# A change to a kernel

A Trainium2 kernel in Tile for eight cores. Each change is traced through the code before it is run; then its result is given, and at the end why.

## The inputs

From the reference program:

~~~python
kernel_name = 'mk_conv_preact_d2_conv_nchw256_d268d0'
~~~

The reference program's inputs, by name, type and shape, before any split over the cores:

~~~text
x: bfloat16 [32, 256, 32, 32]
L0_conv_weight: bfloat16 [256, 256, 3, 3]
L0_conv_bias: bfloat16 [256]
L1_conv_w1: bfloat16 [64, 256]
L1_conv_bn_gamma: bfloat16 [64]
L1_conv_bn_beta: bfloat16 [64]
L1_conv_bn_mean: bfloat16 [64]
L1_conv_bn_var: bfloat16 [64]
L1_conv_w2: bfloat16 [784, 64]
L1_conv_b2: bfloat16 [784]
~~~

## The kernel

This version passes the check below.

~~~python
import numpy as np
import concourse.bass as bass
from concourse import mybir
from concourse import replica_groups as RG
from concourse.libnrt import PhysicalAddress
BF = mybir.dt.bfloat16
F16 = mybir.dt.float16
F32 = mybir.dt.float32
AF = mybir.ActivationFunctionType
ALU = mybir.AluOpType
NI = 4
HW = 1024
RB, CB = 11, 4
NW = RB * CB
PS = 24
Q = 126
def input_shard_spec():
    return {"x": (("core_a", "core_b", "hbm"), None, None, None)}
def kernel(tc, ins, outs):
    nc = tc.nc
    out = outs[0]
    x = ins["x"]
    gmat = np.zeros((128, 128), np.float32)
    for c in range(128):
        gmat[c, (c // 8) * 8:(c // 8) * 8 + 8] = 1.0 / 8.0
    par = (np.arange(128) // 16) % 2
    const = np.concatenate([gmat, (par == 0)[:, None], (par == 1)[:, None], np.eye(128)], axis=1).astype(np.float32)
    const_d = nc.inline_tensor(const)
    with tc.tile_pool(name="land", bufs=1, space=bass.MemoryType.DRAM) as dpool, \
            tc.sbuf_pool(name="persist", bufs=1) as pp, \
            tc.sbuf_pool(name="work", bufs=2) as wk, \
            tc.psum_pool(name="ps_mm", bufs=2) as ps_mm, \
            tc.psum_pool(name="ps_x", bufs=1) as ps_x, \
            tc.psum_pool(name="ps_gen", bufs=4) as ps_gen, \
            tc.psum_pool(name="ps_c", bufs=1) as ps_c:
        land = [dpool.tile([8, 256, HW], BF, name=f"land{i}") for i in range(NI)]
        xt = [pp.tile([128, 2, HW], BF, name=f"x{i}") for i in range(NI)]
        with tc.collective(replica_groups=[list(range(8))], shared_outs=[l[:] for l in land], sems=NI) as cc:
            cst = pp.tile([128, 258], F32, name="cst")
            nc.sync.dma_start(out=xt[0][:], in_=x[0].rearrange("(h c) y w -> c h (y w)", h=2))
            nc.scalar.dma_start(out=cst[:], in_=const_d[:])
            wraw = [pp.tile([128, 2304], BF, name=f"wraw{i}") for i in range(2)]
            wv = ins["L0_conv_weight"]
            for oh in range(2):
                eng = nc.scalar if oh else nc.sync
                eng.dma_start(out=wraw[oh][:], in_=wv[oh * 128:(oh + 1) * 128].rearrange("o c i j -> o (c i j)"))
            for i in range(1, NI):
                nc.sync.dma_start(out=xt[i][:], in_=x[i].rearrange("(h c) y w -> c h (y w)", h=2))
            w1raw = pp.tile([128, 256], BF, name="w1raw")
            w2raw = pp.tile([98, 8, 128], BF, name="w2raw")
            b2raw = pp.tile([16, 49], BF, name="b2raw")
            cbb = pp.tile([128, 2], BF, name="cbb")
            bnb = pp.tile([128, 4], BF, name="bnb")
            with nc.allow_non_contiguous_dma(reason="small parameter loads"):
                nc.scalar.dma_start(out=cbb[:], in_=ins["L0_conv_bias"].rearrange("(h c) -> c h", h=2))
                for d in range(2):
                    nc.scalar.dma_start(out=w1raw[64 * d:64 * d + 64, :], in_=ins["L1_conv_w1"][:, :])
                    nc.scalar.dma_start(out=w2raw[:, :, 64 * d:64 * d + 64],
                                        in_=ins["L1_conv_w2"].rearrange("(t r) o -> r t o", r=98))
                    for n, nm in enumerate(("bn_gamma", "bn_beta", "bn_mean", "bn_var")):
                        nc.scalar.dma_start(out=bnb[64 * d:64 * d + 64, n:n + 1],
                                            in_=ins["L1_conv_" + nm].rearrange("(c o) -> c o", o=1))
                nc.scalar.dma_start(out=b2raw[:], in_=ins["L1_conv_b2"].rearrange("(g k) -> g k", g=16))
            gm = cst[:, 0:128]
            m0, m1 = cst[:, 128:129], cst[:, 129:130]
            eps = pp.tile([128, 1], F32, name="eps")
            nc.vector.memset(eps[:], 1e-5)
            warm = pp.tile([128, 1], F32, name="warm")
            nc.scalar.activation(warm[:], eps[:], AF.Sqrt)
            ident = pp.tile([128, 128], BF, name="ident")
            nc.vector.tensor_copy(ident[:], cst[:, 130:258])
            cbias = pp.tile([128, 2], F32, name="cbias")
            nc.vector.tensor_copy(cbias[:], cbb[:])
            apad = [pp.tile([128, 2, 34, 34], F16, name=f"apad{i}") for i in range(2)]
            zpad = [pp.tile([128, 2, CB, 39, 14], BF, name=f"zpad{i}") for i in range(2)]
            yt = [pp.tile([128, CB, 33, 8], BF, name=f"yt{i}") for i in range(2)]
            for t in apad:
                nc.gpsimd.memset(t[:], 0.0)
            for t in zpad:
                nc.gpsimd.memset(t[:], 0.0)
            for t in yt:
                nc.gpsimd.memset(t[:, :, 32, :], 0.0)
            wp = pp.tile([128, 16, 168], BF, name="wp")
            nc.gpsimd.memset(wp[:], 0.0)
            bp = pp.tile([16, 168], BF, name="bp")
            nc.gpsimd.memset(bp[:], 0.0)
            def stats(src, tag):
                st = wk.tile([128, 2, 2, 6], F32, name="st" + tag)
                mv = wk.tile([128, 2, 2], F32, name="mv" + tag)
                for h in range(2):
                    for k in range(2):
                        nc.vector.bn_stats(st[:, h, k, :], src[:, h, 512 * k:512 * k + 512])
                    nc.vector.bn_aggr(mv[:, h, :], st[:, h, :, :])
                sq = wk.tile([128, 2], F32, name="sq" + tag)
                nc.vector.tensor_tensor(sq[:], mv[:, :, 0], mv[:, :, 0], ALU.mult)
                nc.vector.tensor_tensor(mv[:, :, 1], mv[:, :, 1], sq[:], ALU.add)
                ps = ps_mm.tile([128, 512], F32, name="mm")
                nc.tensor.matmul(ps[:, 0:4], gm, mv[:].rearrange("p h s -> p (h s)"), start=True, stop=True)
                gv = wk.tile([128, 2, 2], F32, name="gv" + tag)
                nc.vector.tensor_copy(gv[:].rearrange("p h s -> p (h s)"), ps[:, 0:4])
                sc = wk.tile([128, 2, 2], F32, name="sc" + tag)
                nc.vector.tensor_tensor(sq[:], gv[:, :, 0], gv[:, :, 0], ALU.mult)
                nc.vector.tensor_tensor(sq[:], gv[:, :, 1], sq[:], ALU.subtract)
                nc.vector.tensor_scalar(sq[:], sq[:], 0.0, None, ALU.max)
                nc.scalar.activation(sq[:], sq[:], AF.Sqrt, bias=eps[:, 0:1])
                nc.vector.reciprocal(sc[:, :, 0], sq[:])
                nc.vector.scalar_tensor_tensor(sc[:, :, 1], gv[:, :, 0], -1.0, sc[:, :, 0], ALU.mult, ALU.mult)
                return sc
            wT = pp.tile([128, 2, 9, 256], F16, name="wT")
            def prep_conv_w():
                for ch in range(2):
                    for t0 in range(0, 9, 4):
                        n = min(4, 9 - t0)
                        ps = ps_gen.tile([128, 4, 256], BF, name="gen")
                        for t in range(n):
                            for oh in range(2):
                                src = wraw[oh][:].rearrange("o (c t) -> o c t", t=9)[:, ch * 128:ch * 128 + 128, t0 + t]
                                nc.tensor.transpose(ps[:, t, oh * 128:oh * 128 + 128], src, ident[:])
                        nc.vector.tensor_scalar(wT[:, ch, t0:t0 + n, :], ps[:, 0:n, :], 65504.0, -65504.0, ALU.min, ALU.max)
            w1T = pp.tile([128, 2, 128], BF, name="w1T")
            bnsc = pp.tile([128, 2], F32, name="bnsc")
            ab = pp.tile([Q, 16, PS], BF, name="ab")
            def prep_involution():
                ps = ps_gen.tile([128, 4, 256], BF, name="gen")
                for h in range(2):
                    nc.tensor.transpose(ps[:, 0, h * 128:h * 128 + 128], w1raw[:, h * 128:h * 128 + 128], ident[:])
                nc.vector.tensor_copy(w1T[:].rearrange("p h o -> p (h o)"), ps[:, 0, :])
                ps = ps_gen.tile([128, 1024], BF, name="gen")
                for t in range(8):
                    nc.tensor.transpose(ps[:, 98 * t:98 * t + 98], w2raw[:, t, :], ident[0:98, 0:98])
                nc.vector.tensor_copy(wp[:].rearrange("p g (a b) -> p g a b", b=14)[:, :, 2:9, 7:14], ps[:, 0:784].rearrange("p (g i j) -> p g i j", g=16, i=7))
                nc.vector.tensor_copy(bp[:].rearrange("p (a b) -> p a b", b=14)[:, 2:9, 7:14], b2raw[:].rearrange("g (i j) -> g i j", i=7))
                ps = ps_gen.tile([128, 512], F32, name="gen")
                for r in range(3):
                    for s in range(8):
                        nc.tensor.matmul(ps[0:Q, (r * 8 + s) * 16:(r * 8 + s) * 16 + 16],
                                         bp[:, 14 * (2 - r) + 7 - s:14 * (2 - r) + 7 - s + Q], ident[0:16, 0:16], start=True, stop=True)
                nc.vector.tensor_copy(ab[:].rearrange("p g s -> p s g"), ps[0:Q, 0:384].rearrange("p (s g) -> p s g", g=16))
                bnf = pp.tile([128, 4], F32, name="bnf")
                nc.vector.tensor_copy(bnf[:], bnb[:])
                sd = pp.tile([128, 2], F32, name="sd")
                nc.scalar.activation(sd[:, 0:1], bnf[:, 3:4], AF.Sqrt, bias=eps[:, 0:1])
                nc.vector.reciprocal(sd[:, 1:2], sd[:, 0:1])
                nc.vector.tensor_tensor(bnsc[:, 0:1], bnf[:, 0:1], sd[:, 1:2], ALU.mult)
                nc.vector.tensor_tensor(sd[:, 0:1], bnf[:, 2:3], bnsc[:, 0:1], ALU.mult)
                nc.vector.tensor_tensor(bnsc[:, 1:2], bnf[:, 1:2], sd[:, 0:1], ALU.subtract)
            def pre_stage(i):
                X = xt[i]
                sc = stats(X, "a")
                for h in range(2):
                    nc.scalar.activation(apad[i % 2][:, h, 1:33, 1:33], X[:, h, :].rearrange("p (y w) -> p y w", y=32),
                                         AF.Identity, bias=sc[:, h, 1:2], scale=sc[:, h, 0:1])
            def conv_steps(i, oh):
                X = xt[i]
                ap = apad[i % 2]
                for rh in range(2):
                    ps = ps_mm.tile([128, 512], F32, name="mm")
                    n = 0
                    for ch in range(2):
                        for t in range(9):
                            ti, tj = t // 3, t % 3
                            nc.tensor.matmul(ps[:], wT[:, ch, t, oh * 128:oh * 128 + 128],
                                             ap[:, ch, 16 * rh + ti:16 * rh + ti + 16, tj:tj + 32],
                                             start=(n == 0), stop=(n == 17))
                            n += 1
                            if n % 3 == 0 and n < 18:
                                yield
                    q = wk.tile([128, 512], F16, name="q")
                    nc.vector.tensor_scalar(q[:], ps[:], 65504.0, -65504.0, ALU.min, ALU.max)
                    xs = X[:, oh, 512 * rh:512 * rh + 512]
                    nc.vector.scalar_tensor_tensor(xs, q[:], cbias[:, oh:oh + 1], xs, ALU.add, ALU.add)
                    yield
            def gen_steps(i, h, A, xw):
                X = xt[i]
                zp = zpad[i % 2]
                y = yt[i % 2]
                if h == 0:
                    sc = stats(X, "b")
                    for hh in range(2):
                        xr = X[:, hh, :].rearrange("p (y w) -> p y w", y=32)
                        for cb in range(CB):
                            lo, hi = max(0, 8 * cb - 3), min(32, 8 * cb + 11)
                            o = zp[:, hh, cb, 3:35, lo - 8 * cb + 3:hi - 8 * cb + 3]
                            nc.vector.tensor_scalar(o, xr[:, :, lo:hi], sc[:, hh, 0:1], sc[:, hh, 1:2], ALU.mult, ALU.add)
                    for rh in range(2):
                        ps = ps_mm.tile([128, 512], F32, name="mm")
                        for hh in range(2):
                            nc.tensor.matmul(ps[:], w1T[:, hh, :], zp[:, hh, :, 3 + 16 * rh:19 + 16 * rh, 3:11],
                                             start=(hh == 0), stop=(hh == 1))
                        nc.scalar.activation(y[:, :, 16 * rh:16 * rh + 16, :], ps[:].rearrange("p (c y w) -> p c y w", c=CB, y=16),
                                             AF.Relu, bias=bnsc[:, 1:2], scale=bnsc[:, 0:1])
                    yield
                for bp2 in range(2):
                    px = ps_x.tile([128, 2, CB, 128], BF, name="px")
                    for u in range(2):
                        blk = 2 * bp2 + u
                        for cb in range(CB):
                            nc.tensor.transpose(px[0:Q, u, cb, :], zp[:, h, cb, 9 * blk:9 * blk + 9, :].rearrange("p a b -> p (a b)"), ident[:])
                    nc.vector.tensor_copy(xw[0:Q, 0, 2 * bp2:2 * bp2 + 2], px[0:Q])
                    yield
                nc.sync.dma_start(out=xw[0:84, 1, 0:4], in_=xw[42:126, 0, 0:4])
                nc.sync.dma_start(out=xw[84:126, 1, 0:3], in_=xw[0:42, 0, 1:4])
                nc.sync.dma_start(out=xw[0:42, 2, 0:3], in_=xw[84:126, 0, 0:3])
                nc.sync.dma_start(out=xw[42:126, 2, 0:3], in_=xw[0:84, 0, 1:4])
                yv = y[:].rearrange("o cb (rb r) s -> o r s rb cb", r=3)
                Af = A[:].rearrange("q g s w -> q (g s) w")
                chunks = [(k, min(11, 192 - k)) for k in range(0, 192, 11)]
                for c0 in range(0, len(chunks), 2):
                    pair = chunks[c0:c0 + 2]
                    tiles = [ps_gen.tile([128, 11, NW], F32, name="gen") for _ in pair]
                    for j in range(11):
                        for u, (k0, n) in enumerate(pair):
                            if j >= n:
                                continue
                            g, s = divmod(k0 + j, PS)
                            r, s = divmod(s, 8)
                            lo = 64 * u
                            nc.tensor.matmul(tiles[u][0:Q, j, :],
                                             wp[lo:lo + 64, 8 * h + g, 14 * (2 - r) + 7 - s:14 * (2 - r) + 7 - s + Q],
                                             yv[lo:lo + 64, r, s, :, :], start=True, stop=True)
                    for u, (k0, n) in enumerate(pair):
                        if i == NI - 1 and u == 1:
                            nc.vector.tensor_copy(Af[:, k0:k0 + n, :], tiles[u][0:Q, 0:n, :])
                        else:
                            nc.scalar.copy(Af[:, k0:k0 + n, :], tiles[u][0:Q, 0:n, :])
                    yield
            def con_steps(i, h, A, xw):
                X = xt[i]
                for r0 in range(0, RB, 2):
                    nr = min(2, RB - r0)
                    pc = ps_c.tile([128, 2, 6, 32], F32, name="pc")
                    for rb in range(r0, r0 + nr):
                        for cb in range(CB):
                            w = rb * CB + cb
                            for t in range(4):
                                o = pc[32 * t:32 * t + 32, :, 3 * (rb - r0):3 * (rb - r0) + 3, 8 * cb:8 * cb + 8]
                                l = xw[0:Q, rb % 3, rb // 3, cb, 32 * t:32 * t + 32]
                                nc.tensor.matmul(o, l, ab[:, 8 * h + 2 * t:8 * h + 2 * t + 2, :], start=True, stop=False,
                                                 tile_position=(0, 32 * t))
                            for t in range(4):
                                o = pc[32 * t:32 * t + 32, :, 3 * (rb - r0):3 * (rb - r0) + 3, 8 * cb:8 * cb + 8]
                                l = xw[0:Q, rb % 3, rb // 3, cb, 32 * t:32 * t + 32]
                                nc.tensor.matmul(o, l, A[:, 2 * t:2 * t + 2, :, w], start=False, stop=True,
                                                 tile_position=(0, 32 * t))
                    rows = min(6, 32 - 3 * r0)
                    tt = wk.tile([128, 192], F32, name="tt", bufs=3)
                    xs = X[:, h, 96 * r0:96 * r0 + 32 * rows]
                    nc.vector.scalar_tensor_tensor(tt[:, 0:32 * rows], pc[:, 0, 0:rows, :].rearrange("p r c -> p (r c)"), m0, xs, ALU.mult, ALU.add)
                    nc.vector.scalar_tensor_tensor(xs, pc[:, 1, 0:rows, :].rearrange("p r c -> p (r c)"), m1, tt[:, 0:32 * rows], ALU.mult, ALU.add)
                    yield
            def merge(*streams):
                live = [[g, n, 0] for g, n in streams if g is not None]
                while live:
                    live.sort(key=lambda e: (e[2] + 0.5) / e[1])
                    e = live[0]
                    if next(e[0], StopIteration) is StopIteration:
                        live.remove(e)
                    else:
                        e[2] += 1
            def run(f, *a):
                f(*a)
                return
                yield
            xw = [pp.tile([128, 3, 4, CB, 128], BF, name=f"xw{k}") for k in range(2)]
            for k in range(2):
                nc.gpsimd.memset(xw[k][64:128, 1, 3], 0.0)
            pre_stage(0)
            prep_conv_w()
            merge((conv_steps(0, 0), 12))
            prep_involution()
            pre_stage(1)
            merge((conv_steps(0, 1), 12))
            prev = None
            for i in range(NI):
                for h in range(2):
                    A = wk.tile([Q, 8, PS, NW], BF, name="A", bufs=3)
                    nxt = conv_steps(i + 1, h) if i + 1 < NI else None
                    pre = run(pre_stage, i + 2) if (h == 1 and i + 2 < NI) else None
                    con = con_steps(*prev) if prev else None
                    merge((gen_steps(i, h, A, xw[h]), 12), (con, 6), (nxt, 12), (pre, 1))
                    prev = (i, h, A, xw[h])
            merge((con_steps(*prev), 6))
            for arm in tc.SwitchCoreId([mybir.EngineType.Pool], n=128):
                r = arm.logical % 8
                base = arm.logical - r
                p0 = RG.logical_to_physical_core_id(base, 0)
                pa = PhysicalAddress.from_phys(p0, node_id=0)
                if r != 0:
                    mask = RG.get_dma_mask_from_physical(arm.pa.phys, p0)
                    for i in range(NI):
                        cc.remote_dma(land[i][r].rearrange("(h p) x -> p h x", h=2), xt[i][:],
                                      remote_sem=cc.sems[i], pid=pa.pnc, routing_id=pa.rid, dma_engine_mask=mask)
                else:
                    cc.wait_entry_barrier(synchronizes=[l[:] for l in land])
                    tot = sum(bin(RG.get_dma_mask_from_physical(RG.logical_to_physical_core_id(base + c, 0), p0)).count("1")
                              for c in range(1, 8))
                    ov = out.rearrange("(r i) c y w -> i r c (y w)", i=NI)
                    for i in range(NI):
                        nc.gpsimd.dma_start(ov[i, 0].rearrange("(h p) x -> p h x", h=2), xt[i][:])
                        cc.wait_inc(cc.sems[i], tot, acquire=[land[i][:]])
                        nc.gpsimd.dma_start(ov[i, 1:8], land[i][1:8])
~~~

## The check

Each version is built for the chip and then run in the instruction-level simulator with its race detector on. The run must end, and the outputs must be finite and agree with the reference within bounds. A version can fail by a data race, a semaphore race, a deadlock, NaN or inf, wrong values, a read of memory that it has not written, or a refusal by the build. The simulator fills memory that was never written with NaN and refuses most reads of bytes that still belong to an earlier tile. Tile gives a tile its slot at its first write; tiles of one tag take their slots in the order in which the code first writes them, while other ready work may be reordered; a deadlock over slots is found when the kernel is built.

## Change 1, to the kernel above

~~~diff
--- before.py
+++ after.py
@@ -2,6 +2,7 @@
 import concourse.bass as bass
 from concourse import mybir
 from concourse import replica_groups as RG
+from concourse.dve_ops import TENSOR_ADD_SAT
 from concourse.libnrt import PhysicalAddress
 BF = mybir.dt.bfloat16
 F16 = mybir.dt.float16
@@ -14,8 +15,18 @@
 NW = RB * CB
 PS = 24
 Q = 126
+FMAX = 65504.0
 def input_shard_spec():
     return {"x": (("core_a", "core_b", "hbm"), None, None, None)}
+def merge(*streams):
+    live = [[g, n, 0] for g, n in streams if g is not None]
+    while live:
+        live.sort(key=lambda e: (e[2] + 0.5) / e[1])
+        e = live[0]
+        if next(e[0], StopIteration) is StopIteration:
+            live.remove(e)
+        else:
+            e[2] += 1
 def kernel(tc, ins, outs):
     nc = tc.nc
     out = outs[0]
@@ -29,62 +40,73 @@
     with tc.tile_pool(name="land", bufs=1, space=bass.MemoryType.DRAM) as dpool, \
             tc.sbuf_pool(name="persist", bufs=1) as pp, \
             tc.sbuf_pool(name="work", bufs=2) as wk, \
-            tc.psum_pool(name="ps_mm", bufs=2) as ps_mm, \
-            tc.psum_pool(name="ps_x", bufs=1) as ps_x, \
+            tc.psum_pool(name="ps_cv", bufs=2) as ps_cv, \
             tc.psum_pool(name="ps_gen", bufs=4) as ps_gen, \
             tc.psum_pool(name="ps_c", bufs=1) as ps_c:
         land = [dpool.tile([8, 256, HW], BF, name=f"land{i}") for i in range(NI)]
         xt = [pp.tile([128, 2, HW], BF, name=f"x{i}") for i in range(NI)]
-        with tc.collective(replica_groups=[list(range(8))], shared_outs=[l[:] for l in land], sems=NI) as cc:
+        with tc.collective(replica_groups=[list(range(8))], shared_outs=[l[:] for l in land], sems=NI + 1) as cc:
+            def xload(i):
+                nc.sync.dma_start(out=xt[i][:], in_=x[i].rearrange("(h c) y w -> c h (y w)", h=2))
             cst = pp.tile([128, 258], F32, name="cst")
-            nc.sync.dma_start(out=xt[0][:], in_=x[0].rearrange("(h c) y w -> c h (y w)", h=2))
+            wpool_cm = tc.sbuf_pool(name="wload", bufs=1)
+            wpool = wpool_cm.__enter__()
+            wraw = [wpool.tile([128, 2304], BF, name=f"wraw{i}") for i in range(2)]
+            wq = [wpool.tile([128, 2304], F16, name=f"wq{i}") for i in range(2)]
+            wv = ins["L0_conv_weight"]
+            xload(0)
             nc.scalar.dma_start(out=cst[:], in_=const_d[:])
-            wraw = [pp.tile([128, 2304], BF, name=f"wraw{i}") for i in range(2)]
-            wv = ins["L0_conv_weight"]
             for oh in range(2):
-                eng = nc.scalar if oh else nc.sync
-                eng.dma_start(out=wraw[oh][:], in_=wv[oh * 128:(oh + 1) * 128].rearrange("o c i j -> o (c i j)"))
+                nc.sync.dma_start(out=wraw[oh][:], in_=wv[oh * 128:(oh + 1) * 128].rearrange("o c i j -> o (c i j)"))
             for i in range(1, NI):
-                nc.sync.dma_start(out=xt[i][:], in_=x[i].rearrange("(h c) y w -> c h (y w)", h=2))
+                xload(i)
             w1raw = pp.tile([128, 256], BF, name="w1raw")
             w2raw = pp.tile([98, 8, 128], BF, name="w2raw")
             b2raw = pp.tile([16, 49], BF, name="b2raw")
             cbb = pp.tile([128, 2], BF, name="cbb")
             bnb = pp.tile([128, 4], BF, name="bnb")
+            ae = [pp.tile([128, 2, 34, 2, 17], F16, name=f"ae{i}") for i in range(2)]
+            V = [pp.tile([128, 2, 4, 34, 16], F16, name=f"V{i}") for i in range(2)]
+            zpad = [pp.tile([128, 2, CB, 39, 14], BF, name=f"zpad{i}") for i in range(2)]
+            yt = [pp.tile([128, CB, 33, 8], BF, name=f"yt{i}") for i in range(2)]
+            wp = pp.tile([128, 16, 168], BF, name="wp")
+            bp = pp.tile([16, 168], BF, name="bp")
+            xw = [pp.tile([128, 3, 4, CB, 128], BF, name=f"xw{k}") for k in range(2)]
+            nc.gpsimd.memset(ae[0][:], 0.0)
             with nc.allow_non_contiguous_dma(reason="small parameter loads"):
-                nc.scalar.dma_start(out=cbb[:], in_=ins["L0_conv_bias"].rearrange("(h c) -> c h", h=2))
+                nc.gpsimd.dma_start(out=cbb[:], in_=ins["L0_conv_bias"].rearrange("(h c) -> c h", h=2))
                 for d in range(2):
-                    nc.scalar.dma_start(out=w1raw[64 * d:64 * d + 64, :], in_=ins["L1_conv_w1"][:, :])
-                    nc.scalar.dma_start(out=w2raw[:, :, 64 * d:64 * d + 64],
+                    nc.gpsimd.dma_start(out=w1raw[64 * d:64 * d + 64, :], in_=ins["L1_conv_w1"][:, :])
+                    nc.gpsimd.dma_start(out=w2raw[:, :, 64 * d:64 * d + 64],
                                         in_=ins["L1_conv_w2"].rearrange("(t r) o -> r t o", r=98))
                     for n, nm in enumerate(("bn_gamma", "bn_beta", "bn_mean", "bn_var")):
-                        nc.scalar.dma_start(out=bnb[64 * d:64 * d + 64, n:n + 1],
+                        nc.gpsimd.dma_start(out=bnb[64 * d:64 * d + 64, n:n + 1],
                                             in_=ins["L1_conv_" + nm].rearrange("(c o) -> c o", o=1))
-                nc.scalar.dma_start(out=b2raw[:], in_=ins["L1_conv_b2"].rearrange("(g k) -> g k", g=16))
+                nc.gpsimd.dma_start(out=b2raw[:], in_=ins["L1_conv_b2"].rearrange("(g k) -> g k", g=16))
+            nc.gpsimd.memset(wp[:], 0.0)
+            nc.gpsimd.memset(bp[:], 0.0)
+            nc.gpsimd.memset(ae[1][:], 0.0)
+            for k in range(2):
+                nc.gpsimd.memset(zpad[k][:], 0.0)
+                nc.gpsimd.memset(yt[k][:, :, 32, :], 0.0)
+                nc.gpsimd.memset(xw[k][64:128, 1, 3], 0.0)
             gm = cst[:, 0:128]
             m0, m1 = cst[:, 128:129], cst[:, 129:130]
-            eps = pp.tile([128, 1], F32, name="eps")
-            nc.vector.memset(eps[:], 1e-5)
+            idf = cst[:, 130:258]
+            eps = pp.tile([128, 2], F32, name="eps")
+            nc.vector.memset(eps[:, 0:1], 1e-5)
+            nc.vector.memset(eps[:, 1:2], 0.25e-5)
             warm = pp.tile([128, 1], F32, name="warm")
-            nc.scalar.activation(warm[:], eps[:], AF.Sqrt)
+            nc.scalar.activation(warm[:], eps[:, 0:1], AF.Sqrt)
             ident = pp.tile([128, 128], BF, name="ident")
-            nc.vector.tensor_copy(ident[:], cst[:, 130:258])
+            nc.vector.tensor_copy(ident[:], idf)
+            idq = {}
+            for v in (0.5, 0.25, -0.25):
+                idq[v] = pp.tile([128, 128], F16, name=f"idq{len(idq)}")
+                nc.vector.tensor_scalar(idq[v][:], idf, v, None, ALU.mult)
             cbias = pp.tile([128, 2], F32, name="cbias")
             nc.vector.tensor_copy(cbias[:], cbb[:])
-            apad = [pp.tile([128, 2, 34, 34], F16, name=f"apad{i}") for i in range(2)]
-            zpad = [pp.tile([128, 2, CB, 39, 14], BF, name=f"zpad{i}") for i in range(2)]
-            yt = [pp.tile([128, CB, 33, 8], BF, name=f"yt{i}") for i in range(2)]
-            for t in apad:
-                nc.gpsimd.memset(t[:], 0.0)
-            for t in zpad:
-                nc.gpsimd.memset(t[:], 0.0)
-            for t in yt:
-                nc.gpsimd.memset(t[:, :, 32, :], 0.0)
-            wp = pp.tile([128, 16, 168], BF, name="wp")
-            nc.gpsimd.memset(wp[:], 0.0)
-            bp = pp.tile([16, 168], BF, name="bp")
-            nc.gpsimd.memset(bp[:], 0.0)
-            def stats(src, tag):
+            def stats(src, tag, var_scale, eps_col):
                 st = wk.tile([128, 2, 2, 6], F32, name="st" + tag)
                 mv = wk.tile([128, 2, 2], F32, name="mv" + tag)
                 for h in range(2):
@@ -94,7 +116,7 @@
                 sq = wk.tile([128, 2], F32, name="sq" + tag)
                 nc.vector.tensor_tensor(sq[:], mv[:, :, 0], mv[:, :, 0], ALU.mult)
                 nc.vector.tensor_tensor(mv[:, :, 1], mv[:, :, 1], sq[:], ALU.add)
-                ps = ps_mm.tile([128, 512], F32, name="mm")
+                ps = ps_gen.tile([128, 512], F32, name="gen")
                 nc.tensor.matmul(ps[:, 0:4], gm, mv[:].rearrange("p h s -> p (h s)"), start=True, stop=True)
                 gv = wk.tile([128, 2, 2], F32, name="gv" + tag)
                 nc.vector.tensor_copy(gv[:].rearrange("p h s -> p (h s)"), ps[:, 0:4])
@@ -102,21 +124,31 @@
                 nc.vector.tensor_tensor(sq[:], gv[:, :, 0], gv[:, :, 0], ALU.mult)
                 nc.vector.tensor_tensor(sq[:], gv[:, :, 1], sq[:], ALU.subtract)
                 nc.vector.tensor_scalar(sq[:], sq[:], 0.0, None, ALU.max)
-                nc.scalar.activation(sq[:], sq[:], AF.Sqrt, bias=eps[:, 0:1])
+                nc.scalar.activation(sq[:], sq[:], AF.Sqrt, bias=eps[:, eps_col:eps_col + 1], scale=var_scale)
                 nc.vector.reciprocal(sc[:, :, 0], sq[:])
                 nc.vector.scalar_tensor_tensor(sc[:, :, 1], gv[:, :, 0], -1.0, sc[:, :, 0], ALU.mult, ALU.mult)
                 return sc
-            wT = pp.tile([128, 2, 9, 256], F16, name="wT")
+            U = pp.tile([128, 2, 4, 3, 256], F16, name="U")
+            TAPS = (((0, 0.5),), ((0, 0.25), (1, 0.25), (2, 0.25)), ((0, 0.25), (1, -0.25), (2, 0.25)), ((2, 0.5),))
             def prep_conv_w():
-                for ch in range(2):
-                    for t0 in range(0, 9, 4):
-                        n = min(4, 9 - t0)
-                        ps = ps_gen.tile([128, 4, 256], BF, name="gen")
-                        for t in range(n):
-                            for oh in range(2):
-                                src = wraw[oh][:].rearrange("o (c t) -> o c t", t=9)[:, ch * 128:ch * 128 + 128, t0 + t]
-                                nc.tensor.transpose(ps[:, t, oh * 128:oh * 128 + 128], src, ident[:])
-                        nc.vector.tensor_scalar(wT[:, ch, t0:t0 + n, :], ps[:, 0:n, :], 65504.0, -65504.0, ALU.min, ALU.max)
+                for oh in range(2):
+                    nc.vector.tensor_scalar(wq[oh][:], wraw[oh][:], FMAX, -FMAX, ALU.min, ALU.max)
+                combos = [(ch, k, i) for ch in range(2) for k in range(4) for i in range(3)]
+                Uf = U[:].rearrange("p a b c o -> p (a b c) o")
+                for n0 in range(0, 24, 2):
+                    ps = ps_gen.tile([128, 2, 256], F32, name="gen")
+                    for u in range(2):
+                        ch, k, i = combos[n0 + u]
+                        for oh in range(2):
+                            wvw = wq[oh][:].rearrange("o (c t) -> o c t", t=9)
+                            for m, (j, v) in enumerate(TAPS[k]):
+                                nc.tensor.matmul(ps[:, u, oh * 128:oh * 128 + 128],
+                                                 wvw[:, ch * 128:ch * 128 + 128, 3 * i + j], idq[v][:],
+                                                 start=(m == 0), stop=(m == len(TAPS[k]) - 1))
+                    if (n0 // 2) % 2:
+                        nc.vector.tensor_copy(Uf[:, n0:n0 + 2, :], ps[:])
+                    else:
+                        nc.scalar.copy(Uf[:, n0:n0 + 2, :], ps[:])
             w1T = pp.tile([128, 2, 128], BF, name="w1T")
             bnsc = pp.tile([128, 2], F32, name="bnsc")
             ab = pp.tile([Q, 16, PS], BF, name="ab")
@@ -128,13 +160,16 @@
                 ps = ps_gen.tile([128, 1024], BF, name="gen")
                 for t in range(8):
                     nc.tensor.transpose(ps[:, 98 * t:98 * t + 98], w2raw[:, t, :], ident[0:98, 0:98])
-                nc.vector.tensor_copy(wp[:].rearrange("p g (a b) -> p g a b", b=14)[:, :, 2:9, 7:14], ps[:, 0:784].rearrange("p (g i j) -> p g i j", g=16, i=7))
-                nc.vector.tensor_copy(bp[:].rearrange("p (a b) -> p a b", b=14)[:, 2:9, 7:14], b2raw[:].rearrange("g (i j) -> g i j", i=7))
+                nc.vector.tensor_copy(wp[:].rearrange("p g (a b) -> p g a b", b=14)[:, :, 2:9, 7:14],
+                                      ps[:, 0:784].rearrange("p (g i j) -> p g i j", g=16, i=7))
+                nc.vector.tensor_copy(bp[:].rearrange("p (a b) -> p a b", b=14)[:, 2:9, 7:14],
+                                      b2raw[:].rearrange("g (i j) -> g i j", i=7))
                 ps = ps_gen.tile([128, 512], F32, name="gen")
                 for r in range(3):
                     for s in range(8):
+                        off = 14 * (2 - r) + 7 - s
                         nc.tensor.matmul(ps[0:Q, (r * 8 + s) * 16:(r * 8 + s) * 16 + 16],
-                                         bp[:, 14 * (2 - r) + 7 - s:14 * (2 - r) + 7 - s + Q], ident[0:16, 0:16], start=True, stop=True)
+                                         bp[:, off:off + Q], ident[0:16, 0:16], start=True, stop=True)
                 nc.vector.tensor_copy(ab[:].rearrange("p g s -> p s g"), ps[0:Q, 0:384].rearrange("p (s g) -> p s g", g=16))
                 bnf = pp.tile([128, 4], F32, name="bnf")
                 nc.vector.tensor_copy(bnf[:], bnb[:])
@@ -144,68 +179,100 @@
                 nc.vector.tensor_tensor(bnsc[:, 0:1], bnf[:, 0:1], sd[:, 1:2], ALU.mult)
                 nc.vector.tensor_tensor(sd[:, 0:1], bnf[:, 2:3], bnsc[:, 0:1], ALU.mult)
                 nc.vector.tensor_tensor(bnsc[:, 1:2], bnf[:, 1:2], sd[:, 0:1], ALU.subtract)
-            def pre_stage(i):
+            xbs = {}
+            def pre_steps(i):
                 X = xt[i]
-                sc = stats(X, "a")
+                e = ae[i % 2]
+                sc = stats(X, "a", 0.25, 1)
+                yield
                 for h in range(2):
-                    nc.scalar.activation(apad[i % 2][:, h, 1:33, 1:33], X[:, h, :].rearrange("p (y w) -> p y w", y=32),
-                                         AF.Identity, bias=sc[:, h, 1:2], scale=sc[:, h, 0:1])
+                    xr = X[:, h, :].rearrange("p (y w e) -> p y w e", y=32, e=2)
+                    for par_ in range(2):
+                        o = e[:, h, 1:33, 1 - par_, par_:par_ + 16]
+                        nc.scalar.activation(o, xr[:, :, :, par_], AF.Identity, bias=sc[:, h, 1:2], scale=sc[:, h, 0:1])
+                yield
+                E0, E1 = e[:, :, :, 0, 0:16], e[:, :, :, 0, 1:17]
+                O0, O1 = e[:, :, :, 1, 0:16], e[:, :, :, 1, 1:17]
+                for k, (a, b, op) in enumerate(((E0, E1, ALU.subtract), (O0, E1, ALU.add), (E1, O0, ALU.subtract), (O1, O0, ALU.subtract))):
+                    eng = nc.vector if (i == 0 or k < 2) else nc.gpsimd
+                    eng.tensor_tensor(V[i % 2][:, :, k], a, b, op)
+                xb = wk.tile([128, 2, HW], F32, name="xb")
+                xbs[i] = xb
+                for h in range(2):
+                    nc.vector.tensor_scalar(xb[:, h, :], X[:, h, :], cbias[:, h:h + 1], None, ALU.add)
+                yield
             def conv_steps(i, oh):
                 X = xt[i]
-                ap = apad[i % 2]
+                v = V[i % 2]
                 for rh in range(2):
-                    ps = ps_mm.tile([128, 512], F32, name="mm")
-                    n = 0
-                    for ch in range(2):
-                        for t in range(9):
-                            ti, tj = t // 3, t % 3
-                            nc.tensor.matmul(ps[:], wT[:, ch, t, oh * 128:oh * 128 + 128],
-                                             ap[:, ch, 16 * rh + ti:16 * rh + ti + 16, tj:tj + 32],
-                                             start=(n == 0), stop=(n == 17))
-                            n += 1
-                            if n % 3 == 0 and n < 18:
-                                yield
-                    q = wk.tile([128, 512], F16, name="q")
-                    nc.vector.tensor_scalar(q[:], ps[:], 65504.0, -65504.0, ALU.min, ALU.max)
-                    xs = X[:, oh, 512 * rh:512 * rh + 512]
-                    nc.vector.scalar_tensor_tensor(xs, q[:], cbias[:, oh:oh + 1], xs, ALU.add, ALU.add)
+                    bank = [ps_cv.tile([128, 2, 256], F32, name="cv") for _ in range(2)]
+                    for k in range(4):
+                        n = 0
+                        for ch in range(2):
+                            for ti in range(3):
+                                nc.tensor.matmul(bank[k // 2][:, k % 2, :], U[:, ch, k, ti, oh * 128:oh * 128 + 128],
+                                                 v[:, ch, k, 16 * rh + ti:16 * rh + ti + 16, :],
+                                                 start=(n == 0), stop=(n == 5))
+                                n += 1
+                        if k < 3:
+                            yield
+                    c1 = wk.tile([128, 256], F32, name="c1")
+                    t = wk.tile([128, 256], F32, name="t")
+                    u = wk.tile([128, 256], F32, name="u")
+                    q = wk.tile([128, 16, 16, 2], F16, name="q")
+                    nc.scalar.copy(c1[:], bank[0][:, 1, :])
+                    nc.vector.tensor_tensor(t[:], bank[0][:, 0, :], c1[:], ALU.add)
+                    nc.vector.tensor_tensor(u[:], c1[:], bank[1][:, 0, :], ALU.subtract)
+                    w16 = lambda a: a.rearrange("p (a b) -> p a b", a=16)
+                    nc.vector.custom_op(TENSOR_ADD_SAT, out=q[:, :, :, 0], in0=w16(t[:]), in1=w16(bank[1][:, 0, :]), s0=FMAX, s1=-FMAX)
+                    nc.vector.custom_op(TENSOR_ADD_SAT, out=q[:, :, :, 1], in0=w16(u[:]), in1=w16(bank[1][:, 1, :]), s0=FMAX, s1=-FMAX)
+                    sl = slice(512 * rh, 512 * rh + 512)
+                    nc.gpsimd.tensor_tensor(X[:, oh, sl], q[:].rearrange("p a b c -> p (a b c)"), xbs[i][:, oh, sl], ALU.add)
                     yield
-            def gen_steps(i, h, A, xw):
+            def mid_steps(i):
                 X = xt[i]
                 zp = zpad[i % 2]
                 y = yt[i % 2]
-                if h == 0:
-                    sc = stats(X, "b")
+                sc = stats(X, "b", 1.0, 0)
+                yield
+                for hh in range(2):
+                    xr = X[:, hh, :].rearrange("p (y w) -> p y w", y=32)
+                    for cb in range(CB):
+                        lo, hi = max(0, 8 * cb - 3), min(32, 8 * cb + 11)
+                        o = zp[:, hh, cb, 3:35, lo - 8 * cb + 3:hi - 8 * cb + 3]
+                        eng = nc.gpsimd if (hh == 1 and i > 0) else nc.vector
+                        eng.tensor_scalar(o, xr[:, :, lo:hi], sc[:, hh, 0:1], sc[:, hh, 1:2], ALU.mult, ALU.add)
+                yield
+                for rh in range(2):
+                    ps = ps_gen.tile([128, 512], F32, name="gen")
                     for hh in range(2):
-                        xr = X[:, hh, :].rearrange("p (y w) -> p y w", y=32)
-                        for cb in range(CB):
-                            lo, hi = max(0, 8 * cb - 3), min(32, 8 * cb + 11)
-                            o = zp[:, hh, cb, 3:35, lo - 8 * cb + 3:hi - 8 * cb + 3]
-                            nc.vector.tensor_scalar(o, xr[:, :, lo:hi], sc[:, hh, 0:1], sc[:, hh, 1:2], ALU.mult, ALU.add)
-                    for rh in range(2):
-                        ps = ps_mm.tile([128, 512], F32, name="mm")
-                        for hh in range(2):
-                            nc.tensor.matmul(ps[:], w1T[:, hh, :], zp[:, hh, :, 3 + 16 * rh:19 + 16 * rh, 3:11],
-                                             start=(hh == 0), stop=(hh == 1))
-                        nc.scalar.activation(y[:, :, 16 * rh:16 * rh + 16, :], ps[:].rearrange("p (c y w) -> p c y w", c=CB, y=16),
-                                             AF.Relu, bias=bnsc[:, 1:2], scale=bnsc[:, 0:1])
-                    yield
+                        nc.tensor.matmul(ps[:], w1T[:, hh, :], zp[:, hh, :, 3 + 16 * rh:19 + 16 * rh, 3:11],
+                                         start=(hh == 0), stop=(hh == 1))
+                    nc.scalar.activation(y[:, :, 16 * rh:16 * rh + 16, :], ps[:].rearrange("p (c y w) -> p c y w", c=CB, y=16),
+                                         AF.Relu, bias=bnsc[:, 1:2], scale=bnsc[:, 0:1])
+                yield
+            def win_steps(i, h, xwt):
+                zp = zpad[i % 2]
                 for bp2 in range(2):
-                    px = ps_x.tile([128, 2, CB, 128], BF, name="px")
+                    px = ps_gen.tile([128, 2, CB, 128], BF, name="gen")
                     for u in range(2):
                         blk = 2 * bp2 + u
                         for cb in range(CB):
                             nc.tensor.transpose(px[0:Q, u, cb, :], zp[:, h, cb, 9 * blk:9 * blk + 9, :].rearrange("p a b -> p (a b)"), ident[:])
-                    nc.vector.tensor_copy(xw[0:Q, 0, 2 * bp2:2 * bp2 + 2], px[0:Q])
+                    nc.vector.tensor_copy(xwt[0:Q, 0, 2 * bp2:2 * bp2 + 2], px[0:Q])
                     yield
-                nc.sync.dma_start(out=xw[0:84, 1, 0:4], in_=xw[42:126, 0, 0:4])
-                nc.sync.dma_start(out=xw[84:126, 1, 0:3], in_=xw[0:42, 0, 1:4])
-                nc.sync.dma_start(out=xw[0:42, 2, 0:3], in_=xw[84:126, 0, 0:3])
-                nc.sync.dma_start(out=xw[42:126, 2, 0:3], in_=xw[0:84, 0, 1:4])
+                nc.sync.dma_start(out=xwt[0:84, 1, 0:4], in_=xwt[42:126, 0, 0:4])
+                nc.sync.dma_start(out=xwt[84:126, 1, 0:3], in_=xwt[0:42, 0, 1:4])
+                nc.sync.dma_start(out=xwt[0:42, 2, 0:3], in_=xwt[84:126, 0, 0:3])
+                nc.sync.dma_start(out=xwt[42:126, 2, 0:3], in_=xwt[0:84, 0, 1:4])
+            def gen_steps(i, h, A, xwt):
+                y = yt[i % 2]
                 yv = y[:].rearrange("o cb (rb r) s -> o r s rb cb", r=3)
                 Af = A[:].rearrange("q g s w -> q (g s) w")
                 chunks = [(k, min(11, 192 - k)) for k in range(0, 192, 11)]
                 for c0 in range(0, len(chunks), 2):
+                    if c0 == 4:
+                        yield from win_steps(i, h, xwt)
                     pair = chunks[c0:c0 + 2]
                     tiles = [ps_gen.tile([128, 11, NW], F32, name="gen") for _ in pair]
                     for j in range(11):
@@ -215,87 +282,98 @@
                             g, s = divmod(k0 + j, PS)
                             r, s = divmod(s, 8)
                             lo = 64 * u
-                            nc.tensor.matmul(tiles[u][0:Q, j, :],
-                                             wp[lo:lo + 64, 8 * h + g, 14 * (2 - r) + 7 - s:14 * (2 - r) + 7 - s + Q],
+                            off = 14 * (2 - r) + 7 - s
+                            nc.tensor.matmul(tiles[u][:, j, :], wp[lo:lo + 64, 8 * h + g, off:off + 128],
                                              yv[lo:lo + 64, r, s, :, :], start=True, stop=True)
                     for u, (k0, n) in enumerate(pair):
                         if i == NI - 1 and u == 1:
                             nc.vector.tensor_copy(Af[:, k0:k0 + n, :], tiles[u][0:Q, 0:n, :])
                         else:
                             nc.scalar.copy(Af[:, k0:k0 + n, :], tiles[u][0:Q, 0:n, :])
-                    yield
-            def con_steps(i, h, A, xw):
+                    if (c0 // 2) % 2:
+                        yield
+                yield
+            def con_steps(i, h, A, xwt):
                 X = xt[i]
-                for r0 in range(0, RB, 2):
-                    nr = min(2, RB - r0)
-                    pc = ps_c.tile([128, 2, 6, 32], F32, name="pc")
-                    for rb in range(r0, r0 + nr):
+                for r0 in range(0, RB, 4):
+                    rbs = range(r0, min(r0 + 4, RB))
+                    pc = ps_c.tile([128, 2, 2, 8, 32], F32, name="pc")
+                    for rb in rbs:
+                        b, rr = divmod(rb - r0, 2)
                         for cb in range(CB):
                             w = rb * CB + cb
-                            for t in range(4):
-                                o = pc[32 * t:32 * t + 32, :, 3 * (rb - r0):3 * (rb - r0) + 3, 8 * cb:8 * cb + 8]
-                                l = xw[0:Q, rb % 3, rb // 3, cb, 32 * t:32 * t + 32]
+                            ops = [(pc[32 * t:32 * t + 32, b, :, 3 * rr:3 * rr + 3, 8 * cb:8 * cb + 8],
+                                    xwt[0:Q, rb % 3, rb // 3, cb, 32 * t:32 * t + 32]) for t in range(4)]
+                            for t, (o, l) in enumerate(ops):
                                 nc.tensor.matmul(o, l, ab[:, 8 * h + 2 * t:8 * h + 2 * t + 2, :], start=True, stop=False,
                                                  tile_position=(0, 32 * t))
-                            for t in range(4):
-                                o = pc[32 * t:32 * t + 32, :, 3 * (rb - r0):3 * (rb - r0) + 3, 8 * cb:8 * cb + 8]
-                                l = xw[0:Q, rb % 3, rb // 3, cb, 32 * t:32 * t + 32]
+                            for t, (o, l) in enumerate(ops):
                                 nc.tensor.matmul(o, l, A[:, 2 * t:2 * t + 2, :, w], start=False, stop=True,
                                                  tile_position=(0, 32 * t))
-                    rows = min(6, 32 - 3 * r0)
-                    tt = wk.tile([128, 192], F32, name="tt", bufs=3)
-                    xs = X[:, h, 96 * r0:96 * r0 + 32 * rows]
-                    nc.vector.scalar_tensor_tensor(tt[:, 0:32 * rows], pc[:, 0, 0:rows, :].rearrange("p r c -> p (r c)"), m0, xs, ALU.mult, ALU.add)
-                    nc.vector.scalar_tensor_tensor(xs, pc[:, 1, 0:rows, :].rearrange("p r c -> p (r c)"), m1, tt[:, 0:32 * rows], ALU.mult, ALU.add)
+                    tt = wk.tile([128, 2, 192], F32, name="tt")
+                    pv = [pc[:, :, g2, 0:6, :].rearrange("p b r c -> p b (r c)") for g2 in range(2)]
+                    if r0 + 4 <= RB:
+                        pieces = [(slice(0, 2), 192, 96 * r0)]
+                    else:
+                        pieces = [(slice(0, 1), 192, 96 * r0), (slice(1, 2), 64, 96 * r0 + 192)]
+                    for bs, n, px0 in pieces:
+                        nb = bs.stop - bs.start
+                        xs = X[:, h, px0:px0 + nb * n].rearrange("p (b n) -> p b n", b=nb)
+                        nc.vector.scalar_tensor_tensor(tt[:, bs, 0:n], pv[0][:, bs, 0:n], m0, xs, ALU.mult, ALU.add)
+                        nc.vector.scalar_tensor_tensor(xs, pv[1][:, bs, 0:n], m1, tt[:, bs, 0:n], ALU.mult, ALU.add)
                     yield
-            def merge(*streams):
-                live = [[g, n, 0] for g, n in streams if g is not None]
-                while live:
-                    live.sort(key=lambda e: (e[2] + 0.5) / e[1])
-                    e = live[0]
-                    if next(e[0], StopIteration) is StopIteration:
-                        live.remove(e)
+            ov = out.rearrange("(r i) c y w -> i r c (y w)", i=NI)
+            def exchange(sends, collects):
+                for arm in tc.SwitchCoreId([mybir.EngineType.Pool], n=128):
+                    r = arm.logical % 8
+                    base = arm.logical - r
+                    phys = [RG.logical_to_physical_core_id(base + c, 0) for c in range(8)]
+                    pa = PhysicalAddress.from_phys(phys[0], node_id=0)
+                    if r != 0:
+                        mask = RG.get_dma_mask_from_physical(arm.pa.phys, phys[0])
+                        for i, h, s in sends:
+                            if h is None:
+                                dst, src = land[i][r].rearrange("(h p) x -> p h x", h=2), xt[i][:]
+                            else:
+                                dst, src = land[i][r, 128 * h:128 * h + 128, :], xt[i][:, h, :]
+                            cc.remote_dma(dst, src, remote_sem=cc.sems[s], pid=pa.pnc, routing_id=pa.rid, dma_engine_mask=mask)
                     else:
-                        e[2] += 1
-            def run(f, *a):
-                f(*a)
-                return
-                yield
-            xw = [pp.tile([128, 3, 4, CB, 128], BF, name=f"xw{k}") for k in range(2)]
-            for k in range(2):
-                nc.gpsimd.memset(xw[k][64:128, 1, 3], 0.0)
-            pre_stage(0)
+                        cc.wait_entry_barrier(synchronizes=[l[:] for l in land])
+                        tot = sum(bin(RG.get_dma_mask_from_physical(phys[c], phys[0])).count("1") for c in range(1, 8))
+                        for i, h, s in sends:
+                            if h is None:
+                                nc.gpsimd.dma_start(ov[i, 0].rearrange("(h p) x -> p h x", h=2), xt[i][:])
+                            else:
+                                nc.gpsimd.dma_start(ov[i, 0, 128 * h:128 * h + 128], xt[i][:, h, :])
+                        for i, h, s in collects:
+                            cs = slice(0, 256) if h is None else slice(128 * h, 128 * h + 128)
+                            cc.wait_inc(cc.sems[s], tot, acquire=[land[i][:, cs]])
+                            nc.gpsimd.dma_start(ov[i, 1:8, cs], land[i][1:8, cs])
+            merge((pre_steps(0), 3))
             prep_conv_w()
-            merge((conv_steps(0, 0), 12))
+            wpool_cm.__exit__(None, None, None)
+            apool_cm = tc.sbuf_pool(name="abuf", bufs=3, reuse_waits="tile")
+            apool = apool_cm.__enter__()
+            merge((conv_steps(0, 0), 8))
             prep_involution()
-            pre_stage(1)
-            merge((conv_steps(0, 1), 12))
+            merge((conv_steps(0, 1), 8), (pre_steps(1), 3))
+            merge((conv_steps(1, 0), 8), (mid_steps(0), 3))
             prev = None
-            for i in range(NI):
-                for h in range(2):
-                    A = wk.tile([Q, 8, PS, NW], BF, name="A", bufs=3)
-                    nxt = conv_steps(i + 1, h) if i + 1 < NI else None
-                    pre = run(pre_stage, i + 2) if (h == 1 and i + 2 < NI) else None
-                    con = con_steps(*prev) if prev else None
-                    merge((gen_steps(i, h, A, xw[h]), 12), (con, 6), (nxt, 12), (pre, 1))
-                    prev = (i, h, A, xw[h])
-            merge((con_steps(*prev), 6))
-            for arm in tc.SwitchCoreId([mybir.EngineType.Pool], n=128):
-                r = arm.logical % 8
-                base = arm.logical - r
-                p0 = RG.logical_to_physical_core_id(base, 0)
-                pa = PhysicalAddress.from_phys(p0, node_id=0)
-                if r != 0:
-                    mask = RG.get_dma_mask_from_physical(arm.pa.phys, p0)
-                    for i in range(NI):
-                        cc.remote_dma(land[i][r].rearrange("(h p) x -> p h x", h=2), xt[i][:],
-                                      remote_sem=cc.sems[i], pid=pa.pnc, routing_id=pa.rid, dma_engine_mask=mask)
-                else:
-                    cc.wait_entry_barrier(synchronizes=[l[:] for l in land])
-                    tot = sum(bin(RG.get_dma_mask_from_physical(RG.logical_to_physical_core_id(base + c, 0), p0)).count("1")
-                              for c in range(1, 8))
-                    ov = out.rearrange("(r i) c y w -> i r c (y w)", i=NI)
-                    for i in range(NI):
-                        nc.gpsimd.dma_start(ov[i, 0].rearrange("(h p) x -> p h x", h=2), xt[i][:])
-                        cc.wait_inc(cc.sems[i], tot, acquire=[land[i][:]])
-                        nc.gpsimd.dma_start(ov[i, 1:8], land[i][1:8])
+            for s in range(2 * NI):
+                i, h = divmod(s, 2)
+                A = apool.tile([Q, 8, PS, NW], BF, name="A")
+                unit = s + 3
+                cv = conv_steps(*divmod(unit, 2)) if unit < 2 * NI else None
+                pre = pre_steps(unit // 2 + 1) if (unit % 2 == 1 and unit // 2 + 1 < NI) else None
+                mid = mid_steps(i + 1) if (h == 1 and i + 1 < NI) else None
+                con = con_steps(*prev) if prev else None
+                merge((gen_steps(i, h, A, xw[h]), 7), (con, 3), (cv, 8), (pre, 3), (mid, 3))
+                if prev and prev[1] == 1:
+                    j = prev[0]
+                    exchange([(j, None, j)], [(j - 1, None, j - 1)] if j else [])
+                prev = (i, h, A, xw[h])
+                if s == 2 * NI - 1:
+                    exchange([(NI - 1, 0, NI - 1)], [(NI - 2, None, NI - 2)])
+            merge((con_steps(*prev), 3))
+            exchange([(NI - 1, 1, NI)], [(NI - 1, 0, NI - 1), (NI - 1, 1, NI)])
+            apool_cm.__exit__(None, None, None)
~~~

### Trace

1. Hunks, in order.
- Header: imports `TENSOR_ADD_SAT`, adds `FMAX`, moves `merge` to module level.
- Pools: `ps_mm` and `ps_x` go, `ps_cv` (2 slots) comes, `ps_gen` keeps 4, `ps_c` keeps 1 but its tile doubles. `sems=NI + 1`.
- Loads: `wraw` and new `wq` go into pool `wload`; small parameters load through gpsimd; `ae`, `V` replace `apad`.
- Constants: `eps` has two columns, `idq` holds three scaled identities.
- `stats`: PSUM tag `gen`, scale and eps column.
- `prep_conv_w` builds `U`; `pre_steps` builds `V` and `xb`; `conv_steps` works in four products.
- `mid_steps`, `win_steps`, `gen_steps` split the old generator; gen matmuls write 128 partitions.
- `con_steps` takes four row blocks per tile.
- `exchange` is called five times, and pool `abuf` follows the exit of `wload`.

2. PSUM count. `cv` is `[128, 2, 256]` F32, 2048 bytes, one bank, two slots. `gen` is at most 2048 bytes (`[128, 2, CB, 128]` BF, `[128, 2, 256]` F32, `[128, 512]` F32), four slots. `pc` is `[128, 2, 2, 8, 32]` F32, 4096 bytes, two banks. 2 + 4 + 2 = 8 banks, which fits exactly.

3. SBUF, per partition, with `A` in place.
- Persistent: x 16384, cst 1032, w1raw/w2raw/b2raw 2658, ae 9248, V 17408, zpad 17472, yt 4224, wp 5376, bp 336, xw 24576, U 12288, ident and idq 1024, w1T and ab 1280: about 113.5 KB, with under 1 KB of small tiles.
- Work: xb 16384, c1/t/u 6144, q 2048, tt 3072, small statistics: about 28 KB.
- A: 8·24·44·2 = 16896, three slots, 50688.
- About 193,000 bytes against roughly 212,992 usable. `wload` adds 18432, but exits first. No space fault.

4. Is the new convolution algebra right? Padded column w+1 holds x column w. Even w=2m lands in odd parity, index m: `1 - par_` = 1, `0:16`. Odd w lands in parity 0, `1:17`. Thus for output pair j, d0=E0, d1=O0, d2=E1, d3=O1. `V` is d0−d2, d1+d2, d2−d1, d3−d1. `U` is half the usual transform: 0.5g0, 0.25(g0+g1+g2), 0.25(g0−g1+g2), 0.5g2. The variance scale 0.25 with eps `0.25e-5` makes `sc` twice the normal scale and bias, which returns the factor 2. Even output m0+m1+m2 is `t` plus `bank[1][:, 0]`; odd output m1−m2+m3 is `u` plus `bank[1][:, 1]`, where m3 already carries the flipped sign. The algebra gives the same 3×3 convolution. The border cells of `ae` come from the full memsets.

5. `prep_conv_w`: lhsT is `[o, c]` with step 9, rhs the scaled identity, so out is `[c, o]`. Tap index `3 * i + j` matches i = vertical, j = horizontal, and the conv uses `U[:, ch, k, ti]`. Pairs n0=0, 2, ..., 22 fill 24 entries. Groups in one bank follow one another, each closed before the next start, so a cleared bank does not damage an open sum.

6. Conv accumulation: k=0 runs six matmuls into `bank[0][:, 0]`, then k=1 starts in the same bank. The Trainium skill's page "PSUM — Partial Sum Buffer" says a start clears bits, not data; m0 is complete by then. Yields fall between groups, and no other stream writes `cv`.

7. Operands. `tensor_tensor(t, bank0, c1)`, `u`, and both custom ops take one PSUM and one SBUF input; the same page allows at most one PSUM tensor. The gpsimd operations read `V`, `q`, `xbs`, `X`, `zp`: SBUF only. The inside of `TENSOR_ADD_SAT` is not printed; its arguments match add with upper then lower limit.

8. Contraction tile. For r0=0: rb 0,1 in bank b=0, rows 0..5; rb 2,3 in b=1. Pixels 0..384. r0=4: pixels 384..768. r0=8: rb 8,9 in b=0 and rb 10 in b=1, rows 0..2; pieces read 192 from b=0 and 64 from b=1, pixels 768..960 and 960..1024. All read columns are written. Each quadrant has its own `t`; its start is followed by the A matmul before the next window starts there, so the sum holds.

9. Gen matmul: `off` is at most 35, so 35+128 = 163 ≤ 168. The two K=64 row groups go to `tiles[0]` and `tiles[1]`, separate banks. Copies still read `0:Q`.

10. Schedule. Before the loop: pre(0), conv(0,0), conv(0,1) with pre(1), conv(1,0) with mid(0). s=0: conv(1,1), pre(2). s=1: conv(2,0), mid(1), con(0,0). s=2: conv(2,1), pre(3), con(0,1). s=3: conv(3,0), mid(2), con(1,0). s=4: conv(3,1), con(1,1). s=5: mid(3), con(2,0). s=6: con(2,1). s=7: con(3,0).
- `V[0]`, `ae[0]`, `xb` for 2 are rewritten at s=0, after conv(0,1); for 3 at s=2, after conv(1,1).
- mid(2) rewrites `zpad[0]`, `yt[0]` at s=3; their last readers ran at s=1. mid(1) reads X[1] after conv(1,1).
- `xw[0]` is rewritten at s=2, after con(0,0) at s=1.
- con(0,0) writes X[0] after mid(0) has read it.
Every reuse follows its readers in program order, where Tile adds the waits.

11. Slot deadlock? Each `gen` tile is written and evacuated between two yields. `cv` spans yields but belongs to conv alone: two tiles, two slots, freed by copies and adds that need no later matmul. `sc` and `xb` span yields with two slots, in one stream each. No cycle appears.

12. `wload` to `abuf`: `wq` is last read by the `U` matmuls; `apool` opens afterwards with `reuse_waits="tile"`. The first A write would wait for those readers. The builder's code is not printed; nothing printed contradicts it.

13. Unwritten reads in `xw`: plane 1 index 3 is zeroed at 64:128, then 0:84 filled by DMA. Plane 2 is read only at rb 2, 5, 8, indices 0..2. These are all written.

14. Exchange. s=2 sends 0; s=4 sends 1, collects 0; s=6 sends 2, collects 1; s=7 sends (3, half 0) on sem 3, collects 2; the end sends (3, half 1) on sem 4, collects both halves. Each semaphore, 0..4, gets one send per peer and one wait at `tot`. con(3,0) has run by s=7, and con(3,1) touches only half 1. Every send follows the last write of what it sends; `land` slices differ.

15. `wait_entry_barrier` now runs five times on core 0. Could a second call hang or race with landed data? Peers do not wait for core 0 in later rounds in the printed lines, so no cycle shows. Whether a repeated call is harmless lies in unprinted code, so this remains open.

16. Weighing: no printed line leads to a fault. The riskiest new access is the reuse of `wload` bytes by A, closed by the wait that Tile adds before the first A write. The repeated barrier and the custom operation are the residual risks. The forecast is a pass.

Verdict before the run: it passes the check (chance of passing: 71 in 100).

### Result

The version passed the check.

## Why change 1 passed

A near version read memory that it had not written, or went out of bounds:

~~~text
concourse.bass_interp.WorkerFailure: Worker process crashed during simulation: 1 (exit code 1), 2 (exit code 1), 3 (exit code 1), 4 (exit code 1), 5 (exit code 1), 6 (exit code 1), 7 (exit code 1), 8 (exit code 1)
Worker 1 raised RuntimeError: Attempt to read data for sbuf tensor cbias_192 (id: 38) accessed memory that's uninitialized
(The other workers' errors are in this exception's `raised`, and on stderr.)
~~~

From that version to this one:

~~~diff
--- before.py
+++ after.py
@@ -106,4 +106,5 @@
                 nc.vector.tensor_scalar(idq[v][:], idf, v, None, ALU.mult)
             cbias = pp.tile([128, 2], F32, name="cbias")
+            nc.vector.tensor_copy(cbias[:], cbb[:])
             def stats(src, tag, var_scale, eps_col):
                 st = wk.tile([128, 2, 2, 6], F32, name="st" + tag)
@@ -354,5 +355,4 @@
             apool_cm = tc.sbuf_pool(name="abuf", bufs=3, reuse_waits="tile")
             apool = apool_cm.__enter__()
-            nc.vector.tensor_copy(cbias[:], cbb[:])
             merge((conv_steps(0, 0), 8))
             prep_involution()
~~~

The place where it could most easily have broken is `cbias`. In the kernel before the change only `conv_steps` reads it. Change 1 moves that read into `pre_steps`: `nc.vector.tensor_scalar(xb[:, h, :], X[:, h, :], cbias[:, h:h + 1], None, ALU.add)`. The first reader is therefore traced in `merge((pre_steps(0), 3))`, before `prep_conv_w()` and the first `conv_steps`.

What keeps it right is `nc.vector.tensor_copy(cbias[:], cbb[:])`, standing directly after the allocation. Traced ahead of the read, it gives Tile a write for the read to wait on, and it waits in turn for the gpsimd load of `cbb`.

The near version has this line after `apool = apool_cm.__enter__()`. That is early enough for `conv_steps(0, 0)` but after `pre_steps(0)`. The message names `cbias_192` as uninitialized; the `xb` add in `pre_steps` is the only line that reads `cbias`, and only its trace for `pre_steps(0)` comes before the copy there.

The deciding rule is that a read takes its value from writes traced before it, and a later copy cannot supply it. The order comes from the code, the refusal from the message, and dependency tracking by tile access history from Tile. What the pass shows is for the simulator only.

On a chip. No chip run of this version is shown, and a pass in the simulator leaves that open.

The trace in hindsight. The forecast was right, but no step decided the real risk: `cbias`, whose read moved into `pre_steps`, is never checked for a writer before its first read. Step 13 tests unwritten bytes in `xw` alone.

Step 11 is false in "`sc` and `xb` span yields with two slots, in one stream each": `pre_steps` writes `xb`, and `conv_steps`, another stream, reads it through `xbs[i][:, oh, sl]`. Step 7 is false in "The gpsimd operations read `V`, `q`, `xbs`, `X`, `zp`": they write `V` and `zp`, and the list leaves out their reads of `ae` and `sc`. All of these are in SBUF, so the conclusion of that sentence stands.

Step 7 rested on the unprinted inside of `TENSOR_ADD_SAT`, step 12 on unprinted pool code, and step 15 left the five barrier calls open. The run settles all three for the simulator: the values agree, the reuse of `wload` bytes is accepted, and the repeated barrier neither hangs nor is reported as a race.

To carry over. When a change moves the use of a small parameter tile into an earlier stage, find the first call that traces the moved read and check that the tile's write is traced before that call, not just before the old reader.
